# Splitting the key and query remainder subtractions of the attention stage into per-block Vector instructions for images 1 to 3, with short PSUM memsets between them

A Trainium2 kernel in raw Bass, reviewed for correctness before it was run.

## The reference

~~~python
import numpy as np
import jax
import jax.numpy as jnp
def _softmax(x, axis=-1):
    return jax.nn.softmax(x, axis=axis)
def _gelu(x):
    return jax.nn.gelu(x, approximate=True)
def _silu(x):
    return jax.nn.silu(x)
def _sigmoid(x):
    return jax.nn.sigmoid(x)
def _layernorm(x, axis=-1, eps=1e-05):
    m = jnp.mean(x, axis=axis, keepdims=True)
    v = jnp.var(x, axis=axis, keepdims=True)
    return (x - m) / jnp.sqrt(v + eps)
def _scatter_add(tgt, idx, src, axis=0):
    return tgt.at[idx].add(src)
def _segment_sum(src, seg, n):
    return jax.ops.segment_sum(src, seg, n)
kernel_name = 'mk_conv_preact_d4_conv_nchw64_r2_c9aec5'
def setup_inputs(seed: int=0):
    np.random.seed(seed)
    _w = jnp.asarray
    def _rec_inputs():
        import jax
        import jax.numpy as jnp
        _gk = jax.random.key(seed)
        x = 1.648e-05 + 1 * jax.random.normal(jax.random.fold_in(_gk, 1), (4, 32, 96, 96), jnp.float32)
        return x
    x = _rec_inputs()
    def _L0_conv_setup():
        import jax, jax.numpy as jnp
        import numpy as np
        BLOCK, HALO, HEADS = (8, 3, 4)
        WIN = BLOCK + 2 * HALO
        def _unfold_halo(t, nh, nw):
            B, C = (t.shape[0], t.shape[1])
            tp = jnp.pad(t, ((0, 0), (0, 0), (HALO, HALO), (HALO, HALO)))
            ri = (jnp.arange(nh) * BLOCK)[:, None] + jnp.arange(WIN)
            ci = (jnp.arange(nw) * BLOCK)[:, None] + jnp.arange(WIN)
            p = tp[:, :, ri, :]
            p = p[:, :, :, :, ci]
            p = p.transpose(0, 2, 4, 3, 5, 1)
            return p.reshape(B * nh * nw, WIN * WIN, C)
        key = jax.random.key(seed)
        k1, k2, k3, k4 = jax.random.split(key, 4)
        B, C, H, W = (4, 32, 96, 96)
        d = C // HEADS
        return {'x': jax.random.normal(k1, (B, C, H, W), dtype=jnp.float32), 'w_qkv': jax.random.normal(k2, (3 * C, C), dtype=jnp.float32) * 0.05, 'rel_h': jax.random.normal(k3, (1, WIN, 1, d // 2), dtype=jnp.float32), 'rel_w': jax.random.normal(k4, (1, 1, WIN, d // 2), dtype=jnp.float32)}
    _L0_conv_all = _L0_conv_setup()
    _L0_conv_in = {k: v for k, v in _L0_conv_all.items() if k in ('w_qkv', 'rel_h', 'rel_w')}
    del _L0_conv_all
    def _L1_conv_setup():
        import jax, jax.numpy as jnp
        import numpy as np
        B, C, F, T = (4, 32, 257, 128)
        H, OUT = (128, 32)
        def _lstm(y, W_ih, W_hh, b_ih, b_hh):
            N, Tl, _ = y.shape
            Hd = W_hh.shape[1]
            x_gates = jnp.einsum('ntc,gc->ntg', y, W_ih) + b_ih + b_hh
            def step(carry, xg):
                h, c = carry
                g = xg + h @ W_hh.T
                i, f, gg, o = jnp.split(g, 4, axis=-1)
                c = jax.nn.sigmoid(f) * c + jax.nn.sigmoid(i) * jnp.tanh(gg)
                h = jax.nn.sigmoid(o) * jnp.tanh(c)
                return ((h, c), h)
            h0 = jnp.zeros((N, Hd), y.dtype)
            _, hs = jax.lax.scan(step, (h0, h0), jnp.swapaxes(x_gates, 0, 1))
            return jnp.swapaxes(hs, 0, 1)
        key = jax.random.key(seed)
        ks = jax.random.split(key, 7)
        w = lambda k, shape: jax.random.normal(k, shape, dtype=jnp.float32) * 0.05
        return {'x': jax.random.normal(ks[0], (B, C, F, T), dtype=jnp.float32), 'W_ih': w(ks[1], (4 * H, C)), 'W_hh': w(ks[2], (4 * H, H)), 'b_ih': w(ks[3], (4 * H,)), 'b_hh': w(ks[4], (4 * H,)), 'W_lin': w(ks[5], (OUT, H)), 'b_lin': w(ks[6], (OUT,))}
    _L1_conv_all = _L1_conv_setup()
    _L1_conv_in = {k: v for k, v in _L1_conv_all.items() if k in ('W_ih', 'W_hh', 'b_ih', 'b_hh', 'W_lin', 'b_lin')}
    del _L1_conv_all
    def _L2_conv_setup():
        import jax, jax.numpy as jnp
        import numpy as np
        B, C, H, W = (4, 32, 64, 64)
        KS = 3
        PAD = 1
        N = KS * KS
        def conv2d(x, w, b=None, stride=1, padding=0):
            out = jax.lax.conv_general_dilated(x, w, (stride, stride), [(padding, padding), (padding, padding)], dimension_numbers=('NCHW', 'OIHW', 'NCHW'))
            if b is not None:
                out = out + b[None, :, None, None]
            return out
        key = jax.random.key(seed)
        ks = jax.random.split(key, 6)
        scale = 0.05
        return {'x': jax.random.normal(ks[0], (B, C, H, W), jnp.float32), 'p_w': jax.random.normal(ks[1], (2 * N, C, 3, 3), jnp.float32) * scale, 'p_b': jax.random.normal(ks[2], (2 * N,), jnp.float32) * scale, 'm_w': jax.random.normal(ks[3], (N, C, 3, 3), jnp.float32) * scale, 'm_b': jax.random.normal(ks[4], (N,), jnp.float32) * scale, 'conv_w': jax.random.normal(ks[5], (C, C, KS, KS), jnp.float32) * (1.0 / np.sqrt(C * N))}
    _L2_conv_all = _L2_conv_setup()
    _L2_conv_in = {k: v for k, v in _L2_conv_all.items() if k in ('p_w', 'p_b', 'm_w', 'm_b', 'conv_w')}
    del _L2_conv_all
    def _L3_conv_setup():
        import jax, jax.numpy as jnp
        import numpy as np
        BS = 8
        def _catalan_number(n):
            if n <= 1:
                return 1
            dp = [0] * (n + 1)
            dp[0] = dp[1] = 1
            for i in range(2, n + 1):
                for j in range(i):
                    dp[i] += dp[j] * dp[i - 1 - j]
            return dp[n]
        def _make_catalan_matrix(n):
            cats = [_catalan_number(i) for i in range(2 * n)]
            Mraw = np.array([[cats[i + j] for j in range(n)] for i in range(n)], dtype=np.float64)
            Q, _ = np.linalg.qr(Mraw)
            return Q.astype(np.float32)
        key = jax.random.key(seed)
        x = jax.random.normal(key, (16, 32, 256, 256), dtype=jnp.float32)
        M = jnp.asarray(_make_catalan_matrix(BS))
        return {'x': x, 'M': M}
    _L3_conv_all = _L3_conv_setup()
    _L3_conv_in = {k: v for k, v in _L3_conv_all.items() if k in ('M',)}
    del _L3_conv_all
    return {'x': x, 'L0_conv_w_qkv': _L0_conv_in['w_qkv'], 'L0_conv_rel_h': _L0_conv_in['rel_h'], 'L0_conv_rel_w': _L0_conv_in['rel_w'], 'L1_conv_W_ih': _L1_conv_in['W_ih'], 'L1_conv_W_hh': _L1_conv_in['W_hh'], 'L1_conv_b_ih': _L1_conv_in['b_ih'], 'L1_conv_b_hh': _L1_conv_in['b_hh'], 'L1_conv_W_lin': _L1_conv_in['W_lin'], 'L1_conv_b_lin': _L1_conv_in['b_lin'], 'L2_conv_p_w': _L2_conv_in['p_w'], 'L2_conv_p_b': _L2_conv_in['p_b'], 'L2_conv_m_w': _L2_conv_in['m_w'], 'L2_conv_m_b': _L2_conv_in['m_b'], 'L2_conv_conv_w': _L2_conv_in['conv_w'], 'L3_conv_M': _L3_conv_in['M']}
def reference(x, L0_conv_w_qkv, L0_conv_rel_h, L0_conv_rel_w, L1_conv_W_ih, L1_conv_W_hh, L1_conv_b_ih, L1_conv_b_hh, L1_conv_W_lin, L1_conv_b_lin, L2_conv_p_w, L2_conv_p_b, L2_conv_m_w, L2_conv_m_b, L2_conv_conv_w, L3_conv_M):
    import jax
    import jax.numpy as jnp
    def _L0_conv_ref(x, w_qkv, rel_h, rel_w):
        import jax, jax.numpy as jnp
        import numpy as np
        BLOCK, HALO, HEADS = (8, 3, 4)
        WIN = BLOCK + 2 * HALO
        def _unfold_halo(t, nh, nw):
            B, C = (t.shape[0], t.shape[1])
            tp = jnp.pad(t, ((0, 0), (0, 0), (HALO, HALO), (HALO, HALO)))
            ri = (jnp.arange(nh) * BLOCK)[:, None] + jnp.arange(WIN)
            ci = (jnp.arange(nw) * BLOCK)[:, None] + jnp.arange(WIN)
            p = tp[:, :, ri, :]
            p = p[:, :, :, :, ci]
            p = p.transpose(0, 2, 4, 3, 5, 1)
            return p.reshape(B * nh * nw, WIN * WIN, C)
        B, C, H, W = x.shape
        d = C // HEADS
        nh, nw = (H // BLOCK, W // BLOCK)
        qkv = jnp.einsum('bchw,oc->bohw', x, w_qkv)
        q, k, v = jnp.split(qkv, 3, axis=1)
        q = q.reshape(B, C, nh, BLOCK, nw, BLOCK).transpose(0, 2, 4, 3, 5, 1)
        q = q.reshape(B * nh * nw, BLOCK * BLOCK, C) * d ** (-0.5)
        k = _unfold_halo(k, nh, nw)
        v = _unfold_halo(v, nh, nw)
        q = q.reshape(-1, BLOCK * BLOCK, HEADS, d).transpose(0, 2, 1, 3).reshape(-1, BLOCK * BLOCK, d)
        v = v.reshape(-1, WIN * WIN, HEADS, d).transpose(0, 2, 1, 3).reshape(-1, WIN * WIN, d)
        k = k.reshape(-1, WIN, WIN, HEADS, d).transpose(0, 3, 1, 2, 4).reshape(-1, WIN, WIN, d)
        kh, kw = (k[..., :d // 2], k[..., d // 2:])
        k = jnp.concatenate([kh + rel_h, kw + rel_w], axis=-1).reshape(-1, WIN * WIN, d)
        sim = jnp.einsum('bid,bjd->bij', q, k)
        attn = jax.nn.softmax(sim, axis=-1)
        out = jnp.einsum('bij,bjd->bid', attn, v)
        out = out.reshape(B, nh, nw, HEADS, BLOCK, BLOCK, d)
        out = out.transpose(0, 3, 6, 1, 4, 2, 5).reshape(B, HEADS * d, nh * BLOCK, nw * BLOCK)
        return out
    def _L1_conv_ref(x, W_ih, W_hh, b_ih, b_hh, W_lin, b_lin):
        import jax, jax.numpy as jnp
        import numpy as np
        B, C, F, T = (4, 32, 257, 128)
        H, OUT = (128, 32)
        def _lstm(y, W_ih, W_hh, b_ih, b_hh):
            N, Tl, _ = y.shape
            Hd = W_hh.shape[1]
            x_gates = jnp.einsum('ntc,gc->ntg', y, W_ih) + b_ih + b_hh
            def step(carry, xg):
                h, c = carry
                g = xg + h @ W_hh.T
                i, f, gg, o = jnp.split(g, 4, axis=-1)
                c = jax.nn.sigmoid(f) * c + jax.nn.sigmoid(i) * jnp.tanh(gg)
                h = jax.nn.sigmoid(o) * jnp.tanh(c)
                return ((h, c), h)
            h0 = jnp.zeros((N, Hd), y.dtype)
            _, hs = jax.lax.scan(step, (h0, h0), jnp.swapaxes(x_gates, 0, 1))
            return jnp.swapaxes(hs, 0, 1)
        b, c, f, t = x.shape
        y = x.transpose(0, 2, 3, 1).reshape(b * f, t, c)
        h = _lstm(y, W_ih, W_hh, b_ih, b_hh)
        out = h @ W_lin.T + b_lin
        return out.reshape(b, f, t, -1).transpose(0, 3, 1, 2)
    def _L2_conv_ref(x, p_w, p_b, m_w, m_b, conv_w):
        import jax, jax.numpy as jnp
        import numpy as np
        B, C, H, W = (4, 32, 64, 64)
        KS = 3
        PAD = 1
        N = KS * KS
        def conv2d(x, w, b=None, stride=1, padding=0):
            out = jax.lax.conv_general_dilated(x, w, (stride, stride), [(padding, padding), (padding, padding)], dimension_numbers=('NCHW', 'OIHW', 'NCHW'))
            if b is not None:
                out = out + b[None, :, None, None]
            return out
        b, c, h, w = x.shape
        offset = conv2d(x, p_w, p_b, 1, 1)
        m = jax.nn.sigmoid(conv2d(x, m_w, m_b, 1, 1))
        xp = jnp.pad(x, ((0, 0), (0, 0), (PAD, PAD), (PAD, PAD)))
        Hp, Wp = (h + 2 * PAD, w + 2 * PAD)
        pnx, pny = jnp.meshgrid(jnp.arange(-1, 2), jnp.arange(-1, 2), indexing='ij')
        p_n = jnp.concatenate([pnx.ravel(), pny.ravel()]).astype(x.dtype)
        base_x = jnp.broadcast_to(jnp.arange(1, h + 1)[:, None, None], (h, w, N))
        base_y = jnp.broadcast_to(jnp.arange(1, w + 1)[None, :, None], (h, w, N))
        base = jnp.concatenate([base_x, base_y], axis=-1).astype(x.dtype)
        p = jnp.transpose(offset, (0, 2, 3, 1)) + p_n + base[None]
        px, py = (p[..., :N], p[..., N:])
        qf = jnp.floor(jax.lax.stop_gradient(p))
        qx_lt = jnp.clip(qf[..., :N], 0, Hp - 1).astype(jnp.int32)
        qy_lt = jnp.clip(qf[..., N:], 0, Wp - 1).astype(jnp.int32)
        qx_rb = jnp.clip(qf[..., :N] + 1, 0, Hp - 1).astype(jnp.int32)
        qy_rb = jnp.clip(qf[..., N:] + 1, 0, Wp - 1).astype(jnp.int32)
        pxc = jnp.clip(px, 0, Hp - 1)
        pyc = jnp.clip(py, 0, Wp - 1)
        g_lt = (1 + (qx_lt - pxc)) * (1 + (qy_lt - pyc))
        g_rb = (1 - (qx_rb - pxc)) * (1 - (qy_rb - pyc))
        g_lb = (1 + (qx_lt - pxc)) * (1 - (qy_rb - pyc))
        g_rt = (1 - (qx_rb - pxc)) * (1 + (qy_lt - pyc))
        xp_flat = xp.reshape(b, c, Hp * Wp)
        def gather(qx, qy):
            idx = (qx * Wp + qy).reshape(b, -1)
            out = jax.vmap(lambda xf, i: xf[:, i])(xp_flat, idx)
            return out.reshape(b, c, h, w, N)
        x_off = g_lt[:, None] * gather(qx_lt, qy_lt) + g_rb[:, None] * gather(qx_rb, qy_rb) + g_lb[:, None] * gather(qx_lt, qy_rb) + g_rt[:, None] * gather(qx_rb, qy_lt)
        x_off = x_off * jnp.transpose(m, (0, 2, 3, 1))[:, None]
        x_off = x_off.reshape(b, c, h, w, KS, KS)
        x_off = jnp.transpose(x_off, (0, 1, 2, 4, 3, 5)).reshape(b, c, h * KS, w * KS)
        return conv2d(x_off, conv_w, None, stride=KS, padding=0)
    def _L3_conv_ref(x, M):
        import jax, jax.numpy as jnp
        import numpy as np
        BS = 8
        def _catalan_number(n):
            if n <= 1:
                return 1
            dp = [0] * (n + 1)
            dp[0] = dp[1] = 1
            for i in range(2, n + 1):
                for j in range(i):
                    dp[i] += dp[j] * dp[i - 1 - j]
            return dp[n]
        def _make_catalan_matrix(n):
            cats = [_catalan_number(i) for i in range(2 * n)]
            Mraw = np.array([[cats[i + j] for j in range(n)] for i in range(n)], dtype=np.float64)
            Q, _ = np.linalg.qr(Mraw)
            return Q.astype(np.float32)
        B, C, H, W = x.shape
        n = BS
        xb = x.reshape(B, C, H // n, n, W // n, n)
        out = jnp.einsum('ik,bcpkql,jl->bcpiqj', M, xb, M)
        return out.reshape(B, C, H, W)
    def _gn(v, G=32, eps=1e-05):
        B_, C_, H_, W_ = v.shape
        g = v.reshape(B_, G, C_ // G, H_, W_)
        m = jnp.mean(g, axis=(2, 3, 4), keepdims=True)
        s = jnp.var(g, axis=(2, 3, 4), keepdims=True)
        return ((g - m) / jnp.sqrt(s + eps)).reshape(v.shape)
    def _ln_c(v, eps=1e-06):
        m = jnp.mean(v, axis=1, keepdims=True)
        s = jnp.var(v, axis=1, keepdims=True)
        return (v - m) / jnp.sqrt(s + eps)
    def _ln_t(v, eps=1e-05):
        m = jnp.mean(v, axis=-1, keepdims=True)
        s = jnp.var(v, axis=-1, keepdims=True)
        return (v - m) / jnp.sqrt(s + eps)
    def _to_tokens(v):
        B_, C_, H_, W_ = v.shape
        return v.reshape(B_, C_, H_ * W_).transpose(0, 2, 1)
    def _from_tokens(t, like):
        B_, C_, H_, W_ = like.shape
        return t.transpose(0, 2, 1).reshape(B_, C_, H_, W_)
    x = x + _L0_conv_ref(_gn(x), L0_conv_w_qkv, L0_conv_rel_h, L0_conv_rel_w)
    x = x + _L1_conv_ref(_gn(x), L1_conv_W_ih, L1_conv_W_hh, L1_conv_b_ih, L1_conv_b_hh, L1_conv_W_lin, L1_conv_b_lin)
    x = x + _L2_conv_ref(_gn(x), L2_conv_p_w, L2_conv_p_b, L2_conv_m_w, L2_conv_m_b, L2_conv_conv_w)
    x = x + _L3_conv_ref(_gn(x), L3_conv_M)
    return x
_drawn_inputs = setup_inputs
def setup_inputs(seed=0):
    import zlib
    import numpy as np
    out = dict(_drawn_inputs(seed))
    spreads = {}
    factors = {'L0_conv_rel_h': 8.0,
     'L0_conv_rel_w': 8.0,
     'L1_conv_W_hh': 5.095,
     'L1_conv_b_ih': 6.837,
     'L1_conv_b_hh': 5.571,
     'L2_conv_m_b': 7.388}
    for name, (base, spread) in spreads.items():
        noise = np.random.default_rng([zlib.crc32(name.encode()), seed]).standard_normal(out[name].shape)
        drawn = base * np.exp(spread * noise) if base else spread * noise
        out[name] = jnp.asarray(drawn.astype(out[name].dtype))
    for name, factor in factors.items():
        out[name] = (out[name] * factor).astype(out[name].dtype)
    return out
~~~

## The kernel before

This version passed the check below.

Parts that the change does not touch are left out, as marked.

~~~python
import itertools
from contextlib import ExitStack
import concourse.bass as bass
from concourse import mybir
F32 = mybir.dt.float32
BF16 = mybir.dt.bfloat16
I32 = mybir.dt.int32
U32 = mybir.dt.uint32
ALU = mybir.AluOpType
ACT = mybir.ActivationFunctionType
AX = mybir.AxisListType
P = 128
B, C, H, W = 4, 32, 96, 96
J = 4
R = H // J
HALO = 3
XR = R + 2 * HALO
GN_EPS = 1e-5
BLOCK = 8
WIN = BLOCK + 2 * HALO
HEADS = 4
D = C // HEADS
NB = 6
KEYS = WIN * WIN
HKEYS = KEYS // 2
HWIN = WIN // 2
QS = BLOCK * BLOCK
SCOLS = NB * BLOCK + 2 * HALO
NTERM = 6
ROWS = NTERM * 2 * D
NT = R // BLOCK
NG = 2 * NT
NU = NG * J
KR = 4
SLOTS = (3, 2, 2, 2)
PSLOTS = 4
K_TERMS = (slice(0, 3), slice(3, 5), slice(5, 6))
STORES = 6
HID = 128
CHUNKS = ((0, 8), (8, 24), (24, 48), (48, 96))
CHUNK = max(b - a for a, b in CHUNKS)
LIN = 8
GATE_OF = (1, 2, 0, 3)
BOTH_GATE_OF = (2, 0, 1, 3)
WARM = 4
HIST = 16
NTAP = 9
PADW = W + 2
NOFF = 2 * NTAP
NOUT = NOFF + NTAP
BLK = 32
NCOL = W // BLK
TROWS = R + 2
TABLE = TROWS * PADW * J
MROWS = 8
CH = MROWS * NCOL
OFFSET_ROWS = ((4, 8, 8, 4), (8, 8, 8), (8, 8, 8), (8, 8, 8))
CHUNK_OF = [(p, sum(rows[:m]), rows[m]) for p, rows in enumerate(OFFSET_ROWS) for m in range(len(rows))]
CHUNKS_UPTO = [sum(len(rows) for rows in OFFSET_ROWS[:p]) for p in range(B + 1)]
UNITS = R * NCOL
UNIT_AT = [(n, u) for n, (_, _, rows) in enumerate(CHUNK_OF) for u in range(rows * NCOL)]
GUNITS = NCOL
NGRP = UNITS // GUNITS
GN = GUNITS * BLK
ADDS = 2
NADD = NGRP // ADDS
SLOTS2 = 4
RING = 6
TURNS = [(r, r + 1) for r in range(1, R + 2, 2)] + [(0,)]
HIGH_ORDER = [i + 1 - 2 * (i % 2) for i in range(len(TURNS) - 2)] + [len(TURNS) - 2]
HIGH_AT = {i: n + 1 for n, i in enumerate(HIGH_ORDER)}
TSTORES = ((1, 4, 2, 2), (4, 9, 4, 6), (9, 17, 8, 10), (17, 24, 12, 12), (24, 26, 13, 13), (0, 1, 14, 13))
BS = 8
PAIR = 2 * BS
NPAIR = W // PAIR
FIRST = 4
HALVES = ((0, FIRST), (FIRST, NPAIR))
USES = ((("q", 0), ("o", 0), ("o", 1)), (("k", 0), ("k", 1)), (("v", 0), ("v", 1)), (("v", 2),))
def use_at(G, b, s):
    if s >= len(USES[b]):
        return None
    kind, i = USES[b][s]
    of = {"q": G + 2, "k": G + 2, "v": G + 1, "o": G - 1}[kind]
    return (kind, of, i) if 0 <= of < NG else None
def last_use(G, b, s):
    if s:
        return use_at(G, b, s - 1)
    return use_at(G, b - 1, 2) if b else None
def misc_order():
    order = []
# ... lines 91 to 95 left out
    for U in range(NU):
        for s in range(3):
            if s == 2 and U + 2 < NU:
                order.append(("max", U + 2, 0))
            if use_at(U // J, U % J, s):
                order.append(use_at(U // J, U % J, s))
    return order + [("o", NG - 1, 0), ("o", NG - 1, 1)]
MISC = misc_order()
NM = len(MISC)
MISC_NUMBER = {use: n for n, use in enumerate(MISC)}
def prep_points(p):
    return TABLE_POINTS + 2 * len(OFFSET_ROWS[p])
def due_parts():
    stages = [(6 + 3 * NU + W + prep_points(0), 0)]
# ... lines 110 to 114 left out
    for n, upto in stages:
        due += [PARTS * done + PARTS * (upto - done) * (i + 1) // n for i in range(n)]
        done = upto
    return due
def first_point(due, units):
    return next(i for i, n in enumerate(due) if n >= PARTS * units)
def convolution_points(due):
    convolve_at, add_at = [], []
    for k in range(B * NGRP):
# ... lines 124 to 127 left out
        if k % ADDS == ADDS - 1:
            add_at.append(at + 2)
    return convolve_at, add_at
PARTS = 3
TABLE_POINTS = 4
FLUSH = 8
ATTENDED = (0, 28, 95, 167)
STEPPED = (0, 59, 127, 199)
PREPARED = (0, 66, 138, 210)
SHARED = (213, 216, 230)
REST = (10, 58 + FLUSH)
DUE = due_parts()
CONVOLVE_AT, ADD_AT = convolution_points(DUE)
def network(nc, x_in, l0, l1, l2, l3, out):
# ... lines 142 to 145 left out
    tables = [nc.dram_tensor(f"sample_table{p}", [TABLE, 4 * C], F32, kind="Internal").ap() for p in range(B)]
    k_parts = nc.dram_tensor("k_parts", [2, P, NTERM, NB * KEYS], BF16, kind="Internal").ap()
    q_parts = nc.dram_tensor("q_parts", [2, P, NTERM, NB * 2 * QS], BF16, kind="Internal").ap()
    x_parts = nc.dram_tensor("x_parts", [P, 3, W, R], BF16, kind="Internal").ap()
    ctx = ExitStack()
    with ctx:
        def sb(name, shape, dt=F32, where=ctx):
            return where.enter_context(nc.sbuf_tensor(name, shape, dt))
        def sem(name):
            return ctx.enter_context(nc.semaphore(name))
# ... lines 156 to 194 left out
        with ExitStack() as a0:
            strip = sb("strip", [P, 2, WIN, SCOLS], where=a0)
            xwin = sb("xwin", [P, NB, KEYS], where=a0)
            k32 = sb("k32", [P, NB, KEYS], where=a0)
            kp = sb("kp", [P, 3, NB, KEYS], BF16, where=a0)
            q32 = sb("q32", [P, NB, 2, QS], where=a0)
            qp = sb("qp", [P, 3, NB, 2, QS], BF16, where=a0)
            kst = sb("kst", [P, KR, 2, NB, KEYS], BF16, where=a0)
            qst = sb("qst", [P, KR, 2, NB, 2, QS], BF16, where=a0)
            v = sb("v", [HKEYS, 2, NB * 2, J, HEADS, D + 1], where=a0)
            pt = sb("pt", [HKEYS, PSLOTS, 2, 2, 2 * QS], where=a0)
            mx = sb("mx", [P, 2, 2, NB], where=a0)
            mparts = sb("mparts", [2 * NB, 2, 2, P], BF16, where=a0)
            osb = sb("osb", [P, J, BLOCK * NB * BLOCK], where=a0)
            sums_in = sb("sums_in", [P, 2, 2, BLOCK * NB * BLOCK // 2], where=a0)
        with ExitStack() as a1:
            xs = sb("xs", [P, J, W, R], BF16, where=a1)
            xn = sb("xn", [P, CHUNK, R], where=a1)
            part = sb("part", [P, 3, CHUNK, R], BF16, where=a1)
            sig = sb("sig", [HID, 3, W], where=a1)
            gc = sb("gc", [HID, 2, W], where=a1)
            prod = sb("prod", [HID, 2, W], where=a1)
            tcell = sb("tcell", [HID, W], where=a1)
            hist = sb("hist", [HID, HIST, W], where=a1)
            ones = sb("ones", [96, 2 * W], BF16, where=a1)
            whh = sb("whh", [HID, 4 * HID], where=a1)
            wlin = sb("wlin", [HID, C], where=a1)
        with ExitStack() as a2:
            near = sb("near", [P, TROWS + 1, PADW + 1], where=a2)
            tab = sb("tab", [PADW, TROWS, J, 4 * C], where=a2)
            base = sb("base", [P, UNITS, NOFF], where=a2)
            cw = sb("cw", [P, NTAP, J * BLK], where=a2)
            ot = sb("ot", [P, CH * BLK], where=a2)
            raw = sb("raw", [P, CH, BLK], where=a2)
            pos = sb("pos", [P, CH, NOFF], where=a2)
            posi = sb("posi", [P, CH, NOFF], I32, where=a2)
            flo = sb("flo", [P, CH, NOFF], where=a2)
            gt = sb("gt", [P, CH, NOFF], where=a2)
            frac = sb("frac", [P, CH, NOFF], where=a2)
            rest = sb("rest", [P, CH, NOFF], where=a2)
            mask = sb("mask", [P, CH, NTAP], where=a2)
            mx0 = sb("mx0", [P, CH, NTAP], where=a2)
            mx1 = sb("mx1", [P, CH, NTAP], where=a2)
        with ExitStack() as a3:
            xr = sb("xr", [P, 2, NPAIR, P], where=a3)
            xt = sb("xt", [P, 2, NPAIR, P], where=a3)
        bank0 = ctx.enter_context(nc.psum_tensor("bank0", [P, 512], F32))
        gates_all = ctx.enter_context(nc.psum_tensor("gates", [P, 2048], F32))
        last = [ctx.enter_context(nc.psum_tensor(f"bank{i}", [P, 512], F32)) for i in range(5, 8)]
        bank = [bank0[:, :]] + [gates_all[:, 512 * i:512 * (i + 1)] for i in range(4)] + [b[:, :] for b in last]
        out_ps = [bank[0][:, ADDS * GN * i:ADDS * GN * (i + 1)] for i in range(2)]
        mean_ps = bank[0][:, 2 * ADDS * GN:2 * ADDS * GN + 1]
        var_ps = bank[0][:, 2 * ADDS * GN + 1:2 * ADDS * GN + 2]
        s_ps = bank[1:3]
        st_ps = bank[3:6]
        pv_ps = bank[6]
        misc_ps = bank[7]
        last_ps = (bank[7], bank[1])
        gate = [bank[1 + n][:, 0:2 * W] for n in range(4)]
        warm_ps = bank[7][:, 0:2 * W]
        weight_ps = bank[5][:, 0:GUNITS * NTAP * 4]
        sum_ps = bank[5][:, GUNITS * NTAP * 4:GUNITS * NTAP * 4 + NTAP * C].rearrange("p (n c) -> p n c", c=C)
        lin_ps = [bank[5 if p == 0 else 7][:, 0:LIN * R] for p in range(B)]
        turn_ps = bank[1:5]
        off_ps = bank[6:8]
        t_ps = bank[1:3]
        o_ps = bank[3:5]
        x_loaded = [[sem(f"x_loaded{p}{i}") for i in range(3)] for p in range(B)]
        quart_in = sem("quart_in")
        consts_in = sem("consts_in")
        later_in = sem("later_in")
        temps_in = sem("temps_in")
        pool_step = sem("pool_step")
        weights_ready = sem("weights_ready")
        fills_set = sem("fills_set")
        pool_passed = sem("pool_passed")
        pv_zero = sem("pv_zero")
        stats_done = sem("stats_done")
        gn_aggr = sem("gn_aggr")
        gn_mean = sem("gn_mean")
        gn_step = sem("gn_step")
        gn_dev = sem("gn_dev")
        gn_var = sem("gn_var")
        gn_std = sem("gn_std")
        gn_ready = sem("gn_ready")
        edges_zero = sem("edges_zero")
        pads_mean = sem("pads_mean")
        ones_set = sem("ones_set")
        ones_in = sem("ones_in")
        strip_ready = sem("strip_ready")
        win_ready = sem("win_ready")
        misc_done = sem("misc_done")
        k32_ready = sem("k32_ready")
        k_cast = sem("k_cast")
        k_rest = sem("k_rest")
        k_split = sem("k_split")
        q32_ready = sem("q32_ready")
        q_cast = sem("q_cast")
        q_rest = sem("q_rest")
        q_split = sem("q_split")
        v_ready = sem("v_ready")
        parts_stored = [sem(f"parts_stored{i}") for i in range(2)]
        stacked = [sem(f"stacked{i}") for i in range(KR)]
# ... lines 298 to 363 left out
        MATH = 21
        FIRST_CONSTS = 7
        LATER_CONSTS = 7
        TEMPS = 6
# ... lines 368 to 370 left out
        def windows_of(strip_rows):
            (part, parts), (row, rows), (col, _) = strip_rows.ap
            return bass.AP(strip_rows.tensor, strip_rows.offset, [[part, parts], [BLOCK * col, NB], [row, rows], [col, WIN]])
        def image(p):
            return x[:, p, HALO:HALO + R, :]
        block = ctx.enter_context(nc.Block())
        @block.sync
        def _(sp):
            def load_x(p):
                for i in range(3):
                    rows = slice((0, 11, 19)[i], (11, 19, XR)[i])
                    sp.dma_start(x[:, p, rows, :], x_in[p, :, rows, :]).then_inc(x_loaded[p][i], 16)
            def store_k(p, G, i):
                GG = NG * p + G
                sp.wait_ge(*((k_cast, 2 * GG + i + 1) if i < 2 else (k_split, GG + 1)))
                terms = K_TERMS[i]
                sp.dma_start(k_parts[G % 2, :, terms, :],
                             kp[:, i].rearrange("p b n -> p (b n)").unsqueeze(1).to_broadcast(
                                 [P, terms.stop - terms.start, NB * KEYS])).then_inc(parts_stored[G % 2], 16)
            def store_q(p, G):
                sp.wait_ge(q_split, NG * p + G + 1)
                for terms in K_TERMS:
                    sp.dma_start(q_parts[G % 2, :, terms, :],
                                 qp[:, 0:terms.stop - terms.start].rearrange("p i b s q -> p i (b s q)")).then_inc(parts_stored[G % 2], 16)
            def stacks_free(p, G):
                for j in range(KR):
# ... lines 397 to 482 left out
        def _(pool):
            n = 0
            def then(ins):
                nonlocal n
                ins.then_inc(pool_step, 1)
                n += 1
                pool.wait_ge(pool_step, n)
            pool.memset(eps[:, :], GN_EPS).then_inc(fills_set, 1)
            pool.wait_ge(temps_in, 16 * TEMPS)
            pool.wait_ge(q_split, 2)
            then(pool.tensor_copy(wb[:, :], wih))
            then(pool.tensor_tensor(wih, wih, wb[:, :], ALU.subtract))
            then(pool.tensor_copy(wa[0:96, :], wb[0:96, :]))
            then(pool.tensor_copy(wb[:, :], wih))
            then(pool.tensor_copy(wa[96:128, :], wb[96:128, :]))
            then(pool.tensor_tensor(wih, wih, wb[:, :], ALU.subtract))
            then(pool.tensor_copy(wb[0:32, :], wih[0:32, :]))
            then(pool.memset(wb[96:128, :], 0.0))
            then(pool.tensor_tensor(bias_a[0:96], bias_a[0:96], bias_b[0:96], ALU.add))
            then(pool.tensor_copy(bw[0:96, :], bias_a[0:96]))
            then(pool.tensor_tensor(bias_a[0:96], bias_a[0:96], bw[0:96, :], ALU.subtract))
            then(pool.tensor_copy(bw[32:64, :], bias_a[32:64]))
            then(pool.tensor_copy(bw[64:96, :], bias_a[64:96]))
            then(pool.tensor_tensor(bias_a[64:96], bias_a[64:96], bw[64:96, :], ALU.subtract))
            then(pool.tensor_copy(bw[64:96, :], bias_a[64:96]))
            then(pool.tensor_tensor(kron[:, :], ml, mr, ALU.mult))
# ... lines 509 to 525 left out
        def _(act):
# ... lines 527 to 539 left out
            def attention(p):
# ... lines 541 to 548 left out
                def read_q(G):
                    GG = NG * p + G
                    act.wait_ge(misc_done, NM * p + MISC_NUMBER["q", G, 0] + 1)
                    wait(act, q_split, GG)
                    for slot in range(2):
                        act.activation(q32[:, :, slot, :].rearrange("p k (i j) -> p k i j", j=BLOCK),
                                       misc_ps[:, 0:NB * QS].rearrange("p (i k j) -> p k i j", k=NB, j=BLOCK),
                                       ACT.Copy, scale=hmask[:, slot:slot + 1]).then_inc(q32_ready, 1)
                def cast_q(G, i):
                    GG = NG * p + G
                    if i == 0:
                        wait(act, parts_stored[(GG - 1) % 2], 16 * STORES * ((GG - 1) // 2 + 1))
                        act.wait_ge(q32_ready, 2 * GG + 2)
                    else:
                        act.wait_ge(q_rest, GG + 1)
                    act.activation(qp[:, i], q32[:, :, :, :], ACT.Copy).then_inc(q_cast, 1)
                def cast_k(G, i):
                    GG = NG * p + G
                    if i == 0:
                        wait(act, parts_stored[(GG - 1) % 2], 16 * STORES * ((GG - 1) // 2 + 1))
                        act.wait_ge(k32_ready, 2 * GG + 2)
                    else:
                        act.wait_ge(k_rest, GG + 1)
                    act.activation(kp[:, i], k32[:, :, :], ACT.Copy).then_inc(k_cast, 1)
                def read_v(G, i):
                    act.wait_ge(misc_done, NM * p + MISC_NUMBER["v", G, i] + 1)
# ... lines 575 to 578 left out
                def read_o(G, i):
                    GG = NG * p + G
                    act.wait_ge(misc_done, NM * p + MISC_NUMBER["o", G, i] + 1)
                    wait(act, x_added, 2 * (GG - 1) + i + 1)
                    rows = last_ps[i] if G == NG - 1 else misc_ps
                    act.activation(sums_in[:, i].rearrange("p k n -> p (k n)"), rows[:, 0:NB * QS], ACT.Copy).then_inc(sums_in_done, 1)
                def exps(U, blk):
                    n = NB * (NU * p + U) + blk
# ... lines 587 to 634 left out
            def lstm(p):
                def cast_part(k, i):
                    n = len(CHUNKS) * p + k
                    T = CHUNKS[k][1] - CHUNKS[k][0]
                    if i == 0:
                        act.wait_ge(y_ready, n + 1)
                    else:
                        act.wait_ge(y_rest, n + 1)
                    act.activation(part[:, i, 0:T], xn[:, 0:T], ACT.Copy).then_inc(part_cast, 1)
# ... lines 644 to 649 left out
                for t in range(W):
                    tt = W * p + t
                    h, late = W * (t % 2), W * ((t + 1) % 2)
                    if p == 0:
# ... lines 654 to 660 left out
                        act.activation(sig[:, 2, :], gate[3][:, late:late + W], ACT.Sigmoid).then_inc(o_act, 1)
                    else:
                        act.wait_ge(g_done, tt + 1)
                        act.activation(gc[:, 0, :], gate[0][:, h:h + W], ACT.Tanh)
# ... lines 665 to 674 left out
            def prepare(p):
# ... lines 676 to 678 left out
                def low(i):
                    rows = [r for r in TURNS[i] if r < TROWS]
                    if i % 2 == 0 or i not in HIGH_AT:
                        act.wait_ge(tab_turned, len(TURNS) * p + i + 1)
                    else:
                        act.wait_ge(tab_high, (len(TURNS) - 1) * p + HIGH_AT[i])
                    act.activation(tab[:, rows[0]:rows[-1] + 1, :, 0:2 * C],
# ... lines 686 to 694 left out
                def masks(n):
                    N = CHUNK_OF[n][2] * NCOL
# ... lines 697 to 740 left out
        def _(dve):
# ... lines 742 to 746 left out
            def combine(p, kind, records):
# ... lines 748 to 750 left out
                dve.wait_ge(stats_done, records_made)
                of = conv_stats[:, p, 0:6 * records] if kind == 3 else stats[:, par, kind, 0:6 * records]
                dve.bn_aggr(mv[:, :], of).then_inc(gn_aggr, 1)
                dve.wait_ge(gn_mean, i + 1)
                dve.tensor_copy(mean[:, par, kind:kind + 1], mean_ps).then_inc(gn_step, 1)
                dve.wait_ge(gn_step, 3 * i + 1)
                dve.tensor_tensor(dev[:, :], mv[:, 0:1], mean[:, par, kind:kind + 1], ALU.subtract).then_inc(gn_step, 1)
                dve.wait_ge(gn_step, 3 * i + 2)
                dve.scalar_tensor_tensor(out=var[:, :], in0=dev[:, :], scalar=dev[:, 0:1], in1=mv[:, 1:2],
# ... lines 760 to 767 left out
            def record(p, kind, k, pixels):
                nonlocal records_made
                to = conv_stats[:, p, 6 * k:6 * k + 6] if kind == 3 else stats[:, p % 2, kind, 6 * k:6 * k + 6]
                dve.bn_stats(to, pixels).then_inc(stats_done, 1)
                records_made += 1
# ... lines 773 to 804 left out
                rows = image(p)[:, ADDS * k:ADDS * (k + 1), :].rearrange("p h w -> p (h w)")
                dve.tensor_tensor(rows, out_ps[n % 2], rows, ALU.add).then_inc(rows_added, 1)
                dve.wait_ge(rows_added, n + 1)
                record(p, 3, k, rows)
            def point():
                nonlocal point_count, parts_done, adds_done
                i = point_count
                point_count += 1
                while parts_done < DUE[i]:
                    if parts_done % PARTS == 0:
                        weigh(parts_done // PARTS)
                    elif parts_done % PARTS == 1:
                        add_corners(parts_done // PARTS)
                    else:
                        turn(parts_done // PARTS)
                    parts_done += 1
                while adds_done < B * NADD and ADD_AT[adds_done] <= i:
                    add_rows(adds_done)
                    adds_done += 1
            def points(n):
                for i in range(n):
                    point()
            def attention(p):
                def load_strip(G):
                    GG = NG * p + G
                    if GG >= 2:
                        of_p, of_G = (p, G - 2) if G >= 2 else (p - 1, NG + G - 2)
                        dve.wait_ge(win_ready, GG - 1)
                        dve.wait_ge(misc_done, NM * of_p + MISC_NUMBER["q", of_G, 0] + 1)
                        dve.wait_ge(misc_done, NM * of_p + MISC_NUMBER["k", of_G, 1] + 1)
                    to, of = (slice(HALO, SCOLS), slice(0, SCOLS - HALO)) if G % 2 == 0 else \
                             (slice(0, SCOLS - HALO), slice(W - (SCOLS - HALO), W))
                    t = G // 2
                    dve.tensor_scalar(strip[:, G % 2, :, to], x[:, p, BLOCK * t:BLOCK * t + WIN, of], rstd[:, p % 2, 0:1],
                                      shift[:, p % 2, 0:1], ALU.mult, ALU.add).then_inc(strip_ready, 1)
                def read_k(G, i):
                    GG = NG * p + G
                    dve.wait_ge(misc_done, NM * p + MISC_NUMBER["k", G, i] + 1)
                    if i == 0:
                        wait(dve, k_split, GG)
                    half = slice(HKEYS * i, HKEYS * (i + 1))
                    dve.tensor_tensor(k32[:, :, half].rearrange("p b (i j) -> p b i j", j=WIN),
                                      windows_of(misc_ps[:, 0:HWIN * SCOLS].rearrange("p (i j) -> p i j", j=SCOLS)),
                                      relb[:, half].rearrange("p (i j) -> p i j", j=WIN).unsqueeze(1).to_broadcast([P, NB, HWIN, WIN]),
                                      ALU.add).then_inc(k32_ready, 1)
                def rest_k(G):
                    GG = NG * p + G
                    dve.wait_ge(k_cast, 2 * GG + 1)
                    dve.tensor_tensor(k32[:, :, :], k32[:, :, :], kp[:, 0], ALU.subtract).then_inc(k_rest, 1)
                def split_k(G):
                    GG = NG * p + G
                    dve.wait_ge(k_cast, 2 * GG + 2)
                    dve.tensor_tensor(kp[:, 2], k32[:, :, :], kp[:, 1], ALU.subtract).then_inc(k_split, 1)
                def rest_q(G):
                    GG = NG * p + G
                    dve.wait_ge(q_cast, 2 * GG + 1)
                    dve.tensor_tensor(q32[:, :, :, :], q32[:, :, :, :], qp[:, 0], ALU.subtract).then_inc(q_rest, 1)
                def split_q(G):
                    GG = NG * p + G
                    dve.wait_ge(q_cast, 2 * GG + 2)
                    dve.tensor_tensor(qp[:, 2], q32[:, :, :, :], qp[:, 1], ALU.subtract).then_inc(q_split, 1)
                def row_max(U, j):
                    f = NB * (NU * p + U) + j
                    dve.wait_ge(s_filled, f + 1)
                    dve.tensor_reduce(mx[:, U % 2, j // 3, 2 * (j % 3):2 * (j % 3) + 2],
                                      s_ps[j % 2][:, 0:2 * KEYS].rearrange("p (k n) -> p k n", n=KEYS), AX.X, ALU.max).then_inc(s_read, 1)
                def split_max(U):
                    UU = NU * p + U
                    dve.wait_ge(misc_done, NM * p + MISC_NUMBER["max", U, 0] + 1)
                    if UU >= 2:
                        dve.wait_ge(m_placed[(U - 2) % KR], 32 * ((UU - 2) // KR + 1))
                    src = misc_ps[0:2 * NB, 0:P]
                    dve.tensor_scalar(mparts[:, U % 2, 0, :], src, -1.0, None, ALU.mult).then_inc(m_split, 1)
                    dve.wait_ge(m_split, 2 * UU + 1)
                    dve.scalar_tensor_tensor(out=mparts[:, U % 2, 1, :], in0=src, scalar=-1.0, in1=mparts[:, U % 2, 0, :],
                                             op0=ALU.mult, op1=ALU.subtract).then_inc(m_split, 1)
                def read_sums(U):
                    UU = NU * p + U
                    dve.wait_ge(pv_done, NB * (UU + 1))
                    if U >= J:
                        dve.wait_ge(misc_done, NM * p + MISC_NUMBER["o", U // J - 1, 1] + 1)
                    elif p > 0:
                        dve.wait_ge(misc_done, NM * (p - 1) + MISC_NUMBER["o", NG - 1, 1] + 1)
                    dve.tensor_copy(osb[:, U % J, :], pv_ps[:, 0:NB * QS]).then_inc(pv_read, 1)
                def add_attention(G, i):
                    n = 2 * (NG * p + G) + i
                    dve.wait_ge(sums_in_done, n + 1)
                    dve.reciprocal(sums_in[:, i, 1, :], sums_in[:, i, 1, :]).then_inc(recip_done, 1)
                    dve.wait_ge(recip_done, n + 1)
                    dve.tensor_tensor(sums_in[:, i, 0, :], sums_in[:, i, 0, :], sums_in[:, i, 1, :], ALU.mult).then_inc(quot_done, 1)
                    dve.wait_ge(quot_done, n + 1)
                    top = BLOCK * (G // 2)
                    rows = image(p)[:, top:top + BLOCK, NB * BLOCK * (G % 2):NB * BLOCK * (G % 2 + 1)].rearrange(
                        "p i (t b j) -> p t b i j", b=2, j=BLOCK)[:, :, i]
                    dve.tensor_tensor(rows, sums_in[:, i, 0, :].rearrange("p (t i j) -> p t i j", i=BLOCK, j=BLOCK), rows,
                                      ALU.add).then_inc(x_added, 1)
                    if G % 2 == 1 and i == 1:
                        dve.wait_ge(x_added, n + 1)
                        for k in range(2):
                            half = top + BLOCK // 2 * k
                            record(p, 1, 2 * (G // 2) + k, image(p)[:, half:half + BLOCK // 2, :].rearrange("p h w -> p (h w)"))
                if p == 0:
                    dve.memset(pv_ps[:, :], 0.0).then_inc(pv_zero, 1)
                wait(dve, tab_stored, 16 * len(TSTORES) * p)
                dve.memset(strip[:, 0, :, 0:HALO], 0.0).then_inc(edges_zero, 1)
                dve.memset(strip[:, 1, :, SCOLS - HALO:SCOLS], 0.0).then_inc(edges_zero, 1)
# ... lines 911 to 981 left out
            def lstm(p):
                def columns(k):
# ... lines 984 to 987 left out
                    dve.tensor_scalar(xn[:, 0:last - first], image(p).rearrange("p f t -> p t f")[:, first:last, :],
                                      mean[:, p % 2, 1:2], rstd[:, p % 2, 1:2], ALU.subtract, ALU.mult).then_inc(y_ready, 1)
                def rest_part(k):
                    T = CHUNKS[k][1] - CHUNKS[k][0]
                    dve.wait_ge(part_cast, 2 * (len(CHUNKS) * p + k) + 1)
                    dve.tensor_tensor(xn[:, 0:T], xn[:, 0:T], part[:, 0, 0:T], ALU.subtract).then_inc(y_rest, 1)
                def last_part(k):
                    T = CHUNKS[k][1] - CHUNKS[k][0]
                    dve.wait_ge(part_cast, 2 * (len(CHUNKS) * p + k) + 2)
                    dve.tensor_tensor(part[:, 2, 0:T], xn[:, 0:T], part[:, 1, 0:T], ALU.subtract).then_inc(part_ready, 1)
                def add_linear(g):
                    n = W // LIN * p + g
# ... lines 1000 to 1017 left out
                for t in range(W):
                    tt = W * p + t
                    if p == 0:
# ... lines 1021 to 1025 left out
                        dve.wait_ge(prods_done, 2 * (tt + 1))
                    else:
                        dve.wait_ge(if_act, tt - W + 1)
                        dve.tensor_tensor(prod[:, :, :].rearrange("p k n -> p (k n)"), sig[:, 0:2].rearrange("p k n -> p (k n)"),
# ... lines 1030 to 1046 left out
            def prepare(p):
                def high(i):
                    rows = [r for r in TURNS[i] if r >= 1]
                    if i % 2 == 0:
                        dve.wait_ge(tab_low, len(TURNS) * p + i + 1)
                    else:
                        dve.wait_ge(tab_turned, len(TURNS) * p + i + 1)
                    dve.tensor_copy(tab[:, rows[0] - 1:rows[-1], :, 2 * C:4 * C],
# ... lines 1055 to 1073 left out
            def pixel_math(n):
                p, first, N = CHUNK_OF[n][0], NCOL * CHUNK_OF[n][1], NCOL * CHUNK_OF[n][2]
                k = n * MATH
                assert n < SLOTS2 or parts_done // PARTS >= sum(NCOL * rows for _, _, rows in CHUNK_OF[:n - SLOTS2 + 1])
                def then(ins):
                    nonlocal k
                    ins.then_inc(chain, 1)
                    k += 1
                    dve.wait_ge(chain, k)
# ... lines 1083 to 1095 left out
                then(dve.tensor_tensor(gt[:, 0:N, :], flo[:, 0:N, :], pos[:, 0:N, :], ALU.is_gt))
                then(dve.tensor_tensor(flo[:, 0:N, :], flo[:, 0:N, :], gt[:, 0:N, :], ALU.subtract))
                then(dve.tensor_tensor(frac[:, 0:N, :], pos[:, 0:N, :], flo[:, 0:N, :], ALU.subtract))
                then(dve.tensor_scalar(rest[:, 0:N, :], frac[:, 0:N, :], -1.0, 1.0, ALU.mult, ALU.add))
                then(dve.tensor_scalar(part_of, rows, float(R), None, ALU.is_ge))
# ... lines 1101 to 1142 left out
        def _(pe):
# ... lines 1144 to 1173 left out
            def attention(p):
                def misc_free(n):
                    if n == 0:
                        wait(pe, sums_in_done, 2 * NG * p)
                        return
                    kind, of, i = MISC[n - 1]
                    if kind == "k":
# ... lines 1181 to 1189 left out
                def out_rows(to, i, columns):
                    N = BLOCK * NB * BLOCK // 2
                    for k in range(2):
                        for slot in range(2):
                            for j in columns:
                                mm = pe.matmul(to[C * j:C * (j + 1), N * k:N * (k + 1)], hrows[:, i, k, slot, :],
                                               osb[:, j, :].rearrange("p (t s q) -> p s t q", s=2, q=QS)[:, slot],
                                               start=(slot == 0), stop=(slot == 1))
                    return mm
                def project(kind, G, i):
                    GG = NG * p + G
# ... lines 1201 to 1212 left out
                    elif kind == "k":
                        pe.wait_ge(strip_ready, GG + 1)
                        mm = pe.matmul(misc_ps[:, 0:HWIN * SCOLS], wk[:, :], strip[:, G % 2, HWIN * i:HWIN * (i + 1), :], start=True, stop=True)
                    else:
                        pe.wait_ge(strip_ready, GG + 1)
                        mm = pe.matmul(misc_ps[:, 0:NB * QS], wq[:, :], strip[:, G % 2, HALO:HALO + BLOCK, HALO:HALO + NB * BLOCK],
                                       start=True, stop=True)
                    mm.then_inc(misc_done, 1)
# ... lines 1221 to 1224 left out
                def fill(U, j):
                    UU = NU * p + U
# ... lines 1227 to 1236 left out
                def turned_scores(U, blk):
                    UU = NU * p + U
# ... lines 1239 to 1249 left out
                def sums(U, s):
                    UU = NU * p + U
# ... lines 1252 to 1257 left out
                    for chunk in range(2):
                        for k in range(2):
                            for pair in range(2):
                                at = C * (2 * k + pair)
                                mm = pe.matmul(pv_ps[at:at + 2 * (D + 1), 2 * QS * s:2 * QS * (s + 1)],
                                               v[:, G % 2, 2 * (2 * s + k) + chunk, j, 2 * pair:2 * pair + 2, :].rearrange("p h d -> p (h d)"),
                                               pt[:, (n + k) % PSLOTS, pair, chunk, :], start=(chunk == 0), stop=(chunk == 1))
# ... lines 1265 to 1322 left out
            def lstm(p):
                def both_inputs(first):
# ... lines 1325 to 1329 left out
                    for n, g in enumerate(BOTH_GATE_OF):
                        w = slice(HID * g, HID * (g + 1))
                        pe.matmul(gate[n], wa[:, w], xin, start=True, stop=False, skip_group_check=True)
                        pe.matmul(gate[n], wb[:, w], xin, start=False, stop=False, skip_group_check=True)
# ... lines 1334 to 1344 left out
                def inputs(first, last, gates):
# ... lines 1346 to 1349 left out
                    for n in gates:
                        w = slice(HID * GATE_OF[n], HID * (GATE_OF[n] + 1))
                        at = W * ((first + n // 2) % 2)
                        pre = gate[n][:, at:at + W * (last - first)]
# ... lines 1354 to 1358 left out
                def inputs_ahead(t):
                    if t + 1 == W:
                        return
                    if t % 2 == 1:
                        pe.wait_ge(g_act, W * p + t + 1)
                        inputs(t + 1, t + 3, (0, 1))
                    else:
                        pe.wait_ge(o_act, W * p + t + 1)
                        inputs(t + 1, min(t + 3, W), (2, 3))
# ... lines 1368 to 1413 left out
            def prepare(p):
                def turn(i):
                    pe.wait_ge(near_ready, 5 * p + min(i // 4 + 1, 3) if i < 12 else 5 * p + i - 8)
                    if i >= 4:
                        pe.wait_ge(tab_low, len(TURNS) * p + i - 3)
# ... lines 1419 to 1486 left out
def kernel(**inputs):
# ... lines 1488 to 1493 left out
    def put(name, array):
        array = np.ascontiguousarray(array)
        arrays[name] = array
        return nc.dram_tensor(name, array.shape, mybir.dt.from_np(array.dtype), kind="ExternalInput").ap()
# ... lines 1498 to 1516 left out
    ones_rows = nc.dram_tensor("ones_rows", [2, KR * 2 * NB * KEYS], BF16, kind="ExternalInput").ap()
    arrays["ones_rows"] = np.ones((2, KR * 2 * NB * KEYS), mybir.dt.np(BF16))
    l0 = [put("w_q", diagonal(w_qkv[0:C].T)), put("w_k", diagonal(w_qkv[C:2 * C].T)), put("w_v", diagonal(w_qkv[2 * C:3 * C].T)),
          put("rel", np.tile(rel, (P // D, 1))), put("head_mask", head_mask),
# ... lines 1521 to 1525 left out
    l1 = [put("w_ih", np.tile(a["L1_conv_W_ih"].T, (4, 1))), put("w_hh", a["L1_conv_W_hh"].T),
          put("b_ih", bias_rows(a["L1_conv_b_ih"])), put("b_hh", bias_rows(a["L1_conv_b_hh"])),
          put("w_lin", a["L1_conv_W_lin"].T), put("b_lin", np.tile(a["L1_conv_b_lin"], J)[:, None])]
# ... lines 1529 to 1547 left out
    out = nc.dram_tensor("out", [B, P, R, W], F32, kind="ExternalOutput").ap()
# ... lines 1549 to 1552 left out
~~~

## The change

While images 1 to 3 are in attention, background sampling for the previous image also runs. The long Vector subtractions read two SBUF tensors each and so hold the SBUF interface that Vector shares with GpSimd. The change cuts `rest_k`, `split_k`, `rest_q` and `split_q` into six pieces and puts a small memset between pieces. The memset goes to spare PSUM columns, so it stays off the shared port and lets GpSimd in. Image 0 keeps the single instruction, and the arithmetic is unchanged.

~~~diff
--- before.py
+++ after.py
@@ -248,8 +248,9 @@
         s_ps = bank[1:3]
         st_ps = bank[3:6]
         pv_ps = bank[6]
         misc_ps = bank[7]
+        pause_ps = bank[6][:, NB * QS:NB * QS + 64]
         last_ps = (bank[7], bank[1])
         gate = [bank[1 + n][:, 0:2 * W] for n in range(4)]
         warm_ps = bank[7][:, 0:2 * W]
         weight_ps = bank[5][:, 0:GUNITS * NTAP * 4]
@@ -846,24 +847,44 @@
                     dve.tensor_tensor(k32[:, :, half].rearrange("p b (i j) -> p b i j", j=WIN),
                                       windows_of(misc_ps[:, 0:HWIN * SCOLS].rearrange("p (i j) -> p i j", j=SCOLS)),
                                       relb[:, half].rearrange("p (i j) -> p i j", j=WIN).unsqueeze(1).to_broadcast([P, NB, HWIN, WIN]),
                                       ALU.add).then_inc(k32_ready, 1)
+                def pieces(p, n):
+                    return (slice(0, n),) if p == 0 else [slice(i, i + 1) for i in range(n)]
+                def pause():
+                    dve.memset(pause_ps, 0.0)
                 def rest_k(G):
                     GG = NG * p + G
                     dve.wait_ge(k_cast, 2 * GG + 1)
-                    dve.tensor_tensor(k32[:, :, :], k32[:, :, :], kp[:, 0], ALU.subtract).then_inc(k_rest, 1)
+                    for b in pieces(p, NB):
+                        if b.start:
+                            pause()
+                        ins = dve.tensor_tensor(k32[:, b, :], k32[:, b, :], kp[:, 0, b], ALU.subtract)
+                    ins.then_inc(k_rest, 1)
                 def split_k(G):
                     GG = NG * p + G
                     dve.wait_ge(k_cast, 2 * GG + 2)
-                    dve.tensor_tensor(kp[:, 2], k32[:, :, :], kp[:, 1], ALU.subtract).then_inc(k_split, 1)
+                    for b in pieces(p, NB):
+                        if b.start:
+                            pause()
+                        ins = dve.tensor_tensor(kp[:, 2, b], k32[:, b, :], kp[:, 1, b], ALU.subtract)
+                    ins.then_inc(k_split, 1)
                 def rest_q(G):
                     GG = NG * p + G
                     dve.wait_ge(q_cast, 2 * GG + 1)
-                    dve.tensor_tensor(q32[:, :, :, :], q32[:, :, :, :], qp[:, 0], ALU.subtract).then_inc(q_rest, 1)
+                    for b in pieces(p, NB):
+                        if b.start:
+                            pause()
+                        ins = dve.tensor_tensor(q32[:, b, :, :], q32[:, b, :, :], qp[:, 0, b], ALU.subtract)
+                    ins.then_inc(q_rest, 1)
                 def split_q(G):
                     GG = NG * p + G
                     dve.wait_ge(q_cast, 2 * GG + 2)
-                    dve.tensor_tensor(qp[:, 2], q32[:, :, :, :], qp[:, 1], ALU.subtract).then_inc(q_split, 1)
+                    for b in pieces(p, NB):
+                        if b.start:
+                            pause()
+                        ins = dve.tensor_tensor(qp[:, 2, b], q32[:, b, :, :], qp[:, 1, b], ALU.subtract)
+                    ins.then_inc(q_split, 1)
                 def row_max(U, j):
                     f = NB * (NU * p + U) + j
                     dve.wait_ge(s_filled, f + 1)
                     dve.tensor_reduce(mx[:, U % 2, j // 3, 2 * (j % 3):2 * (j % 3) + 2],
~~~

## The check

The check is the build for the chip, then a run in the instruction-level simulator with its race detector on. The run must end, and the outputs must be finite and agree with the reference within bounds. The ways it can end:

A. it passes
B. a data race: two accesses to the same memory (SBUF, PSUM or DRAM) that nothing orders, a PSUM bank conflict among them
C. a semaphore race: a wait that different increments can meet, or an increment or clear that is not ordered with a wait and can change what the wait sees
D. deadlock or hang: instructions wait on each other for ever, whether the build finds the cycle, the simulator stops, or the run times out
E. NaN or inf turns up in an output or on the way
F. wrong values: finite, but they differ from the reference by more than the check allows
G. a read of memory that was never written or still holds another tile's data, or an access out of bounds
H. the build refuses the kernel: no space, an operand or instruction that the hardware rules do not allow, or a check of the builder such as low-precision accumulation
I. the chip stops the program with an error

## The review, before the run

**Bank 6, the new scratch (least trusted).** `pause_ps = bank[6][:, NB * QS:NB * QS + 64]` covers columns 384 to 447 on all 128 partitions. `pv_ps = bank[6]` is the same 2 KiB bank.

PE writes it in `sums` at `pv_ps[at:at + 2 * (D + 1), 2 * QS * s:2 * QS * (s + 1)]`. With s = 0..2 that is columns 0 to 383, and `at` = 0, 32, 64, 96 touches all four quadrants. The bytes are disjoint, but the bank and every quadrant are shared.

The Trainium skill's PSUM page says a TensorE write and a VectorE write to one bank and quadrant at once collide even at disjoint columns. It asks for ordering by bank, not by address.

**What orders the memset with the sums.** `pause()` is a bare `dve.memset(pause_ps, 0.0)`, with no wait before it and no increment after it. The existing handshake on bank 6 is `dve.wait_ge(pv_done, NB * (UU + 1))` before `read_sums`, and `.then_inc(pv_read, 1)` after it. That protects the read, but not a pause made while PE does the sums of a unit.

Once `pv_read` is raised for one unit, PE may start the next unit's sums. Vector meanwhile goes on to `rest_k`, `split_k`, `rest_q` or `split_q`. Their only waits are `k_cast` or `q_cast`, which come from ScalarE and concern k32, kp, q32 and qp. None says that PE is out of bank 6. In the other direction, `k_rest`, `k_split`, `q_rest` and `q_split` feed the casts and stores of a later group, while the sums of the current group depend on `pt` and `v`. The two streams are therefore unordered.

Each call makes 5 pauses. Four functions over `NG` = 6 groups and 3 images give about 360 memsets inside the attention stage, where PE returns to bank 6 three times per unit. Overlap is practically certain.

**Could the check ignore disjoint columns?** `out_ps` keeps two halves of bank 0, and the earlier version passed. Its add is scheduled by `add_at.append(at + 2)`, and the waits of the convolutions are not shown, so those accesses may be ordered. By contrast `lin_ps` moves between banks 5 and 7, and `warm_ps` occupies part of bank 7. `SLOTS = (3, 2, 2, 2)` looks like the giving up of bank 5, where `weight_ps` and `sum_ps` live, for images 1 to 3. This layout looks like one that keeps engines apart by bank. Some doubt remains.

**Repeated memsets to one address.** Successive pauses write the same bytes on the same engine with no semaphore. Strict in-order execution makes the value harmless. It is a second, smaller race suspicion.

**Semaphore counts.** Each function increments once, on the last `ins`, so `k_rest`, `k_split`, `q_rest` and `q_split` still advance by one per group. Earlier pieces carry no increment. They rely on in-order completion on Vector. No wait value changes, so no deadlock appears.

**Hazards among pieces.** Piece b reads and writes only block b of k32 and kp, or of q32 and qp, so no piece depends on another. Consumers wait for the final increment. Safe.

**Shapes.** `k32[:, b, :]` is [128, 1, 196] and matches `kp[:, 0, b]`. `q32[:, b, :, :]` is [128, 1, 2, 64] and matches `qp[:, 0, b]`. `b.start` is 0 for the first piece and for the whole slice of image 0, so image 0 never pauses. Safe.

**Hardware rules.** The memset is fp32 in PSUM, 64 columns inside one bank, at an aligned start. Safe.

**Values.** `read_sums` reads `pv_ps[:, 0:NB * QS]`, which excludes the paused columns. VectorE writes do not alter the written-bits, so `start=(chunk == 0)` behaves as before. Each element sees the same subtraction. No uninitialised read is added.

**Later use of bank 6.** `off_ps = bank[6:8]` belongs to the prepare stage. The pauses of an image precede that image's prepare stage in Vector's order and occur only in attention. This looks safe, though the waits are partly unseen.

The likely first failure is an unordered Vector write against a PE write in bank 6 during the attention of image 1.

A 25%, B 67%, C 2%, D 2%, E 0.5%, F 1%, G 0.5%, H 1%, I 1%

Forecast: B

## The result

The version failed with a data race.

~~~text
RaceCondition: Single-core race (core 0)
WRITE(bank6) without proper synchronization with prior op WRITE(bank6) which is DVE instruction #871, but this WRITE is only synchronized with DVE instructions through #869.
Prior Instruction I-17903 : DVE Memset out=[dt.float32@bank6_set+384:[[512, 128], [1, 64]]] mode=Const constant=0 
Current Instruction I-17905 : DVE Memset out=[dt.float32@bank6_set+384:[[512, 128], [1, 64]]] mode=Const constant=0 
~~~

## The repair

A later version passed the same check. Against the failing version:

~~~diff
--- before.py
+++ after.py
@@ -243,19 +243,19 @@
         last = [ctx.enter_context(nc.psum_tensor(f"bank{i}", [P, 512], F32)) for i in range(5, 8)]
         bank = [bank0[:, :]] + [gates_all[:, 512 * i:512 * (i + 1)] for i in range(4)] + [b[:, :] for b in last]
         out_ps = [bank[0][:, ADDS * GN * i:ADDS * GN * (i + 1)] for i in range(2)]
         mean_ps = bank[0][:, 2 * ADDS * GN:2 * ADDS * GN + 1]
         var_ps = bank[0][:, 2 * ADDS * GN + 1:2 * ADDS * GN + 2]
         s_ps = bank[1:3]
         st_ps = bank[3:6]
         pv_ps = bank[6]
         misc_ps = bank[7]
-        pause_ps = bank[6][:, NB * QS:NB * QS + 64]
+        pause_ps = bank[5][:, GUNITS * NTAP * 4 + NTAP * C:GUNITS * NTAP * 4 + NTAP * C + 4 * NB * 4].rearrange("p (u b n) -> p u b n", u=4, b=NB)
         last_ps = (bank[7], bank[1])
         gate = [bank[1 + n][:, 0:2 * W] for n in range(4)]
         warm_ps = bank[7][:, 0:2 * W]
         weight_ps = bank[5][:, 0:GUNITS * NTAP * 4]
         sum_ps = bank[5][:, GUNITS * NTAP * 4:GUNITS * NTAP * 4 + NTAP * C].rearrange("p (n c) -> p n c", c=C)
         lin_ps = [bank[5 if p == 0 else 7][:, 0:LIN * R] for p in range(B)]
         turn_ps = bank[1:5]
         off_ps = bank[6:8]
         t_ps = bank[1:3]
@@ -844,50 +844,50 @@
                     if i == 0:
                         wait(dve, k_split, GG)
                     half = slice(HKEYS * i, HKEYS * (i + 1))
                     dve.tensor_tensor(k32[:, :, half].rearrange("p b (i j) -> p b i j", j=WIN),
                                       windows_of(misc_ps[:, 0:HWIN * SCOLS].rearrange("p (i j) -> p i j", j=SCOLS)),
                                       relb[:, half].rearrange("p (i j) -> p i j", j=WIN).unsqueeze(1).to_broadcast([P, NB, HWIN, WIN]),
                                       ALU.add).then_inc(k32_ready, 1)
                 def pieces(p, n):
                     return (slice(0, n),) if p == 0 else [slice(i, i + 1) for i in range(n)]
-                def pause():
-                    dve.memset(pause_ps, 0.0)
+                def pause(use, b):
+                    dve.memset(pause_ps[:, use, b.start], 0.0)
                 def rest_k(G):
                     GG = NG * p + G
                     dve.wait_ge(k_cast, 2 * GG + 1)
                     for b in pieces(p, NB):
                         if b.start:
-                            pause()
+                            pause(0, b)
                         ins = dve.tensor_tensor(k32[:, b, :], k32[:, b, :], kp[:, 0, b], ALU.subtract)
                     ins.then_inc(k_rest, 1)
                 def split_k(G):
                     GG = NG * p + G
                     dve.wait_ge(k_cast, 2 * GG + 2)
                     for b in pieces(p, NB):
                         if b.start:
-                            pause()
+                            pause(1, b)
                         ins = dve.tensor_tensor(kp[:, 2, b], k32[:, b, :], kp[:, 1, b], ALU.subtract)
                     ins.then_inc(k_split, 1)
                 def rest_q(G):
                     GG = NG * p + G
                     dve.wait_ge(q_cast, 2 * GG + 1)
                     for b in pieces(p, NB):
                         if b.start:
-                            pause()
+                            pause(2, b)
                         ins = dve.tensor_tensor(q32[:, b, :, :], q32[:, b, :, :], qp[:, 0, b], ALU.subtract)
                     ins.then_inc(q_rest, 1)
                 def split_q(G):
                     GG = NG * p + G
                     dve.wait_ge(q_cast, 2 * GG + 2)
                     for b in pieces(p, NB):
                         if b.start:
-                            pause()
+                            pause(3, b)
                         ins = dve.tensor_tensor(qp[:, 2, b], q32[:, b, :, :], qp[:, 1, b], ALU.subtract)
                     ins.then_inc(q_split, 1)
                 def row_max(U, j):
                     f = NB * (NU * p + U) + j
                     dve.wait_ge(s_filled, f + 1)
                     dve.tensor_reduce(mx[:, U % 2, j // 3, 2 * (j % 3):2 * (j % 3) + 2],
                                       s_ps[j % 2][:, 0:2 * KEYS].rearrange("p (k n) -> p k n", n=KEYS), AX.X, ALU.max).then_inc(s_read, 1)
                 def split_max(U):
                     UU = NU * p + U
~~~

## Which parts matter

Each of these was run through the same check:

- only the part of the repair at lines 252 to 252 (from `pause_ps = bank[6][:, NB * QS:NB * QS + 64]`) of the failing version: failed with a data race, as before
- the repair without its part at lines 252 to 252 (from `pause_ps = bank[6][:, NB * QS:NB * QS + 64]`) of the failing version: was refused by the build ("IndexError: too many indices for AP: access pattern is 2-dimensional, but 3 were indexed /   line 1154, in _: attention(p) /   line 947, in attention: rest_k(0)")

## Why

**The fault.** `pause_ps = bank[6][:, NB * QS:NB * QS + 64]` names one fixed region, columns 384 to 447 of bank 6. `dve.memset(pause_ps, 0.0)` writes all of it at every call, with no `then_inc` after it and no wait before it. For image 1 and later, `pieces(p, NB)` gives six slices and `if b.start:` calls `pause()` before slices 1 to 5. Each of the four functions therefore writes the same bytes five times per call.

**How the message arises.** A function waits once, at its top, for example `dve.wait_ge(k_cast, 2 * GG + 1)`. Then come piece 0, a memset, piece 1, a memset, and so on, with no wait until the call ends. The second memset has no recorded ordering after the first.

The tool says this directly: the earlier memset is DVE instruction #871, and the later write is "only synchronized with DVE instructions through #869". Both instructions are Vector memsets at `bank6_set+384` with 64 columns. Their numbers, I-17903 and I-17905, leave room for the one subtraction between them.

The checker does not take program order on Vector as ordering two writes to one address. The message names no PE write.

**What the repair does.** It makes two changes together.

- `pause(use, b)` writes `pause_ps[:, use, b.start]`, so each of the 4 functions and each piece has its own 4 columns. No address is written twice in one call.
- `pause_ps` moves to bank 5 with shape (4, 6, 4). The start is 3 * 9 * 4 + 9 * 32 = 396 and the length is 4 * 6 * 4 = 96, so it covers columns 396 to 491. It fits the bank after `weight_ps` and `sum_ps`.

**Reuse in the next group.** The same columns are written again there, and existing handshakes cover that.

- After `rest_k`, `k_rest` leads to a ScalarE cast, and `split_k` waits on `k_cast`.
- After `split_k`, the next `read_k` has `wait(dve, k_split, GG)`.
- After `rest_q`, `q_rest` leads to a cast, and `split_q` waits on `q_cast`.
- After `split_q`, `read_q` waits on `q_split`, then `q32_ready` and `q_cast` lead back to `rest_q`.

Each increment sits on the last piece, behind the memsets of its call. The repair removes the unordered repeat and does not merely hide it, although every write stores the same zero.

**What the part runs decide.** Line 252 alone moves the scratch to bank 5 but leaves `pause()` writing the whole region each time. It still failed with a data race. Leaving bank 6 is therefore not sufficient while every pause writes the same region. The rest of the repair without line 252 was refused because a two-dimensional region was indexed with three indices, so it says nothing about bank 6.

The subtraction pieces and their single increments are unchanged in the repair and have no part in the fault.

**Not settled.** Separate columns inside bank 6, where the printed sums leave 128 free from column 384 on, were not run. Whether the checker would also have objected to a memset beside the PE sums of `pv_ps` in that bank is unknown. Bank 5 holds `weight_ps` and `sum_ps` too. The passing run shows no objection there, but not whether the accesses are ordered or were merely not flagged.

## On a chip

The reported pair should do no harm on a chip: by the code both writes come from Vector, store the same 0.0, and fall outside the `pv_ps[:, 0:NB * QS]` that `read_sums` takes, so their order cannot show. A memset meeting a PE write in the same bank and quadrant is a different matter. The Trainium skill's PSUM page says this raises a collision error even at disjoint columns, but no run here shows whether such a meeting occurs, in bank 6 or, after the repair, in bank 5.

## The review in hindsight

The letter was right, but the cause put first was not the one reported. The review forecast "an unordered Vector write against a PE write in bank 6". The tool reported Vector against Vector.

The review did list the true pair under "Repeated memsets to one address", noting "with no semaphore". It then set it down as "a second, smaller race suspicion" because "Strict in-order execution makes the value harmless." That judged harm on the machine, whereas the check asks whether anything orders the two accesses.

The diff shows the pair: two `pause()` calls lie one subtraction apart, with no wait between them and the same address in both. The surrounding code also shows that program order on Vector is not relied on between dependent steps. `add_attention` waits on `recip_done` and `quot_done` between its own Vector steps, `split_max` waits on `m_split`, and `pixel_math` waits after every step of `then`.

The PE argument needed waits that are left out, so it could only be a likelihood. The part run shows that leaving bank 6 alone does not cure the failure, and whether the PE overlap would also be flagged stays open.

## What to carry to other kernels

When a change adds a dummy or scratch write that repeats, treat it as a real write. For writes other than TensorE's own matmuls, find the wait or explicit drain that orders each write after the previous one to the same bytes, even on one engine and even when the value is constant. If there is none, add one, or give each write its own address and check that a handshake lies between reuses. In PSUM, check as well what orders each write against other engines' accesses to the same bank and quadrant. Moving the scratch to another bank does not order writes that still go to the same bytes.
